# A change to a kernel

A Trainium2 kernel in Tile for eight cores. Each change is traced through the code before it is run; then its result is given, and at the end why.

## The inputs

From the reference program:

~~~python
kernel_name = 'mk_adj_resnorm_d4_adj_256_89f9fb'
~~~

The reference program's inputs, by name, type and shape, before any split over the cores:

~~~text
x: bfloat16 [16, 1024, 256]
adj: bfloat16 [16, 1024, 1024]
L0_gnn_W_q: bfloat16 [256, 256]
L0_gnn_W_k: bfloat16 [256, 256]
L0_gnn_W_v: bfloat16 [256, 256]
L0_gnn_W_e: bfloat16 [8, 1]
L0_gnn_W_o: bfloat16 [256, 256]
L1_gnn_gamma: bfloat16 [256]
L1_gnn_beta: bfloat16 [256]
L1_gnn_W_self: bfloat16 [256, 256]
L1_gnn_W_neigh: bfloat16 [256, 256]
L2_gnn_W_rel: bfloat16 [256, 256]
L2_gnn_b_rel: bfloat16 [256]
L2_gnn_W_root: bfloat16 [256, 256]
L2_gnn_ln_gamma: bfloat16 [256]
L2_gnn_ln_beta: bfloat16 [256]
L3_gnn_eps: bfloat16 [1]
L3_gnn_W1: bfloat16 [256, 512]
L3_gnn_b1: bfloat16 [512]
L3_gnn_W2: bfloat16 [512, 256]
L3_gnn_b2: bfloat16 [256]
~~~

## The kernel

This version passes the check below.

~~~python
from collections import deque
from contextlib import ExitStack
import concourse.bass as bass
from concourse import mybir
from concourse.masks import make_identity
from concourse.replica_groups import get_cc_xor_peer_info
BF = mybir.dt.bfloat16
F32 = mybir.dt.float32
I32 = mybir.dt.int32
ACT = mybir.ActivationFunctionType
ALU = mybir.AluOpType
PSUM = bass.MemoryType.PSUM
BIG = 1e30
EPS = 1e-5
SAFE = 1e25
NB, T, D, H, HD = 2, 8, 256, 8, 32
IB = 256
DVE_HEADS = ((), ())
def input_shard_spec():
    ax = ("core_a", "core_b", "hbm")
    return {"x": (ax, None, None), "adj": (ax, None, None)}
def kernel(tc, ins, outs):
    with ExitStack() as es:
        _body(tc, tc.nc, ins, outs, es)
def _body(tc, nc, ins, outs, es):
    nc.scalar.preload_act_table_set("natural_log_exp_and_others")
    const = es.enter_context(tc.tile_pool(name="const", bufs=1))
    sb = es.enter_context(tc.tile_pool(name="sb", bufs=2))
    small = es.enter_context(tc.tile_pool(name="small", bufs=4))
    ps_ = es.enter_context(tc.tile_pool(name="ps", bufs=1, space=PSUM))
    state = {"step": 0}
    aside = []
    def slot(tag, bufs):
        own = {"y": "as", "xh": "ap", "aT": "ap", "w": "am", "a": "apT", "xx": "an"}.get(tag, tag + "_b")
        return {"tag": own, "bufs": 1} if aside else {"tag": tag, "bufs": bufs}
    def bank(shape, dt, tag="mm"):
        if aside or state["step"] >= 100:
            tag = "sc"
        return ps_.tile(shape, dt, name=tag, tag=tag, bufs={"sc": 5, "mm": 3}[tag])
    xnat = [const.tile([128, T, D], BF, name=f"x0_{b}") for b in range(NB)]
    nat = {}
    def load_x(b):
        nc.sync.dma_start(out=xnat[b][:], in_=ins["x"][b].rearrange("(p t) f -> p t f", t=T))
    def load_adj(b, c):
        nat[b, c] = sb.tile([128, 2, 1024], BF, name="nat", tag="nat", bufs=3)
        nc.sync.dma_start(out=nat[b, c][:], in_=ins["adj"][b].rearrange("(p t) j -> p t j", t=T)[:, 2 * c : 2 * c + 2, :])
    def load_w(name, kt, cols, eng, temp=False):
        w = sb.tile([128, kt, cols], BF, name="P", tag="P", bufs=8) if temp else const.tile([128, kt, cols], BF, name="w_" + name)
        eng.dma_start(out=w[:], in_=ins[name].rearrange("(k p) o -> p k o", p=128))
        return w
    load_x(0)
    we_b = const.tile([128, H], BF, name="we_b")
    nc.scalar.dma_start(out=we_b[:], in_=ins["L0_gnn_W_e"].rearrange("h o -> (o h)").partition_broadcast(128))
    wk, wq = (load_w("L0_gnn_W_" + c, 2, D, nc.scalar, True) for c in "kq")
    load_adj(0, 0)
    wv = load_w("L0_gnn_W_v", 2, D, nc.scalar, True)
    load_adj(0, 1)
    wo = load_w("L0_gnn_W_o", 2, D, nc.sync, True)
    load_adj(0, 2)
    warm = sb.tile([128, 512], BF, name="P", tag="P", bufs=8)
    ident = const.tile([128, 128], BF, name="ident")
    make_identity(nc, ident[:])
    pow2 = const.tile([128, H], F32, name="pow2")
    for h in range(H):
        nc.gpsimd.memset(pow2[:, h : h + 1], float(1 << h))
    eps_t = const.tile([128, 1], F32, name="eps_t")
    nc.gpsimd.memset(eps_t[:], EPS)
    vx = [const.tile([128, T, H, HD + 1], BF, name=f"vx{b}") for b in range(NB)]
    for b in range(NB):
        nc.gpsimd.memset(vx[b][:, :, :, HD : HD + 1], 1.0)
    wef = const.tile([128, H], F32, name="wef")
    neg = const.tile([128, H], F32, name="neg")
    sgn = const.tile([128, H], F32, name="sgn")
    mask = const.tile([128, 1], F32, name="mask")
    maski = const.tile([128, 1], I32, name="maski")
    diag = const.tile([128, H, 128], BF, name="diag")
    def edge_weights():
        nc.vector.tensor_copy(out=wef[:], in_=we_b[:])
        nc.vector.tensor_scalar(out=neg[:], in0=wef[:], scalar1=0.0, scalar2=None, op0=ALU.is_lt)
        nc.vector.tensor_scalar(out=sgn[:], in0=neg[:], scalar1=-2.0, scalar2=1.0, op0=ALU.mult, op1=ALU.add)
        nc.vector.tensor_tensor(out=neg[:], in0=neg[:], in1=pow2[:], op=ALU.mult)
        nc.vector.reduce_sum(out=mask[:], in_=neg[:], axis=mybir.AxisListType.X)
        nc.vector.tensor_copy(out=maski[:], in_=mask[:])
        nc.vector.tensor_tensor(out=wef[:], in0=wef[:], in1=sgn[:], op=ALU.mult)
        nc.vector.tensor_scalar(out=wef[:], in0=wef[:], scalar1=1e-20, scalar2=None, op0=ALU.max)
        nc.vector.tensor_tensor(out=wef[:], in0=wef[:], in1=sgn[:], op=ALU.mult)
        for h in range(H):
            nc.vector.tensor_scalar(out=diag[:, h, :], in0=ident[:], scalar1=wef[:, h : h + 1], scalar2=None, op0=ALU.mult)
    def signs(eng, heads):
        v = eng.value_load(maski[0:1, 0:1], min_val=0, max_val=255)
        return {h: eng.snap((v >> h) & 1, min_val=0, max_val=1) for h in heads}
    wT = {}
    def w_transpose(nm, w, eng, tag="sc"):
        ps = bank([128, 2, D], BF, tag)
        for kt in range(2):
            for ot in range(2):
                nc.tensor.transpose(ps[:, kt, ot * 128 : (ot + 1) * 128], w[:, ot, kt * 128 : (kt + 1) * 128], ident[:])
        wT[nm] = const.tile([128, 2, D], BF, name=f"wT{nm}")
        eng(out=wT[nm][:], in_=ps[:])
    adjT = [const.tile([128, T, 1024], BF, name=f"adjT{b}") for b in range(NB)]
    qT = [const.tile([128, 2, 1024], BF, name=f"qT{b}") for b in range(NB)]
    kT = [const.tile([128, 2, 1024], BF, name=f"kT{b}") for b in range(NB)]
    s_in = [const.tile([128, T], F32, name=f"s_in{b}") for b in range(NB)]
    s_out = [const.tile([128, T], F32, name=f"s_out{b}") for b in range(NB)]
    apn = {}
    for b in range(NB):
        nc.gpsimd.memset(s_out[b][:], 0.0)
    xT = [None] * NB
    def cp(e, out, in_):
        (nc.scalar.copy if e == "A" else nc.vector.tensor_copy)(out=out, in_=in_)
    def x_transpose(b, tag, e):
        xT[b] = sb.tile([128, 2, 1024], BF, name="xT", tag="xT", bufs=1)
        for f in range(2):
            ps = bank([128, 1024], BF, tag)
            for t in range(T):
                nc.tensor.transpose(ps[:, t * 128 : (t + 1) * 128], xnat[b][:, t, f * 128 : (f + 1) * 128], ident[:])
            cp(e[f], xT[b][:, f, :], ps[:])
    def proj(b, nm, hg, ih, tag, e):
        dst = (qT if nm == "q" else kT)[b]
        ps = bank([128, 512], F32, tag)
        sl = slice(ih * 512, (ih + 1) * 512)
        for k in range(2):
            nc.tensor.matmul(ps[:], wT[nm][:, k, hg * 128 : (hg + 1) * 128], xT[b][:, k, sl], start=(k == 0), stop=(k == 1))
        if nm == "k":
            cp(e, dst[:, hg, sl], ps[:])
        elif e == "A":
            nc.scalar.mul(out=dst[:, hg, sl], in_=ps[:], mul=HD**-0.5)
        else:
            nc.vector.tensor_scalar(out=dst[:, hg, sl], in0=ps[:], scalar1=HD**-0.5, scalar2=None, op0=ALU.mult)
    def vproj(b, j2, tag, e):
        ps = bank([128, 2, D], F32, tag)
        for u in range(2):
            for k in range(2):
                jt = j2 * 2 + u
                nc.tensor.matmul(ps[:, u, :], xT[b][:, k, jt * 128 : (jt + 1) * 128], wT["v"][:, k, :], start=(k == 0), stop=(k == 1))
        cp(e, vx[b][:, j2 * 2 : j2 * 2 + 2, :, 0:HD], ps[:].rearrange("p u (h d) -> p u h d", d=HD))
    def adj_T(b, c, u, tag, e):
        ps = bank([128, T, 128], BF, tag)
        for tj in range(T):
            nc.tensor.transpose(ps[:, tj, :], nat[b, c][:, u, bass.DynSlice(tj, 128, T)], ident[:])
        t = 2 * c + u
        cp(e, adjT[b][:, :, t * 128 : (t + 1) * 128], ps[:])
    def adj_mask(b, c, u, pool_an):
        if u == 0:
            apn[b, c] = sb.tile([128, 2, T, IB], BF, name="apn", tag="apn", bufs=2)
        src = adjT[b][:, :, (2 * c + u) * 128 : (2 * c + u + 1) * 128]
        us = slice(u * 128, (u + 1) * 128)
        m = sb.tile([128, T, 128], BF, name="msk", tag="msk", bufs=2)
        nc.vector.tensor_scalar(out=m[:], in0=src, scalar1=0.0, scalar2=-BIG, op0=ALU.is_equal, op1=ALU.mult)
        nc.vector.tensor_tensor(out=apn[b, c][:, 0, :, us], in0=src, in1=m[:], op=ALU.add)
        (nc.gpsimd if pool_an else nc.vector).tensor_tensor(out=apn[b, c][:, 1, :, us], in0=src, in1=m[:], op=ALU.subtract)
    def pool_sum(dst, src, n, length):
        t = sb.tile([128, 1024], F32, name="tree", tag="tree", bufs=1)
        v = t[:, 0 : n * length // 2].rearrange("p (n l) -> p n l", n=n)
        half = length // 2
        nc.gpsimd.tensor_tensor(out=v, in0=src[:, :, 0:half], in1=src[:, :, half:length], op=ALU.add)
        while half > 2:
            half //= 2
            nc.gpsimd.tensor_tensor(out=v[:, :, 0:half], in0=v[:, :, 0:half], in1=v[:, :, half : 2 * half], op=ALU.add)
        nc.gpsimd.tensor_tensor(out=dst, in0=v[:, :, 0], in1=v[:, :, 1], op=ALU.add)
    def degrees(b, c):
        pool_sum(s_in[b][:, 2 * c : 2 * c + 2], nat[b, c][:], 2, 1024)
        z = small.tile([128, T], F32, name="dg", tag="dg")
        pool_sum(z[:], adjT[b][:, :, c * 256 : (c + 1) * 256], T, 256)
        nc.gpsimd.tensor_tensor(out=s_out[b][:], in0=z[:], in1=s_out[b][:], op=ALU.add)
    def inv_sqrt(dst, sg, n):
        z = small.tile([128, n], F32, name="z", tag=f"z{n}")
        nc.vector.tensor_scalar(out=z[:], in0=dst, scalar1=0.0, scalar2=None, op0=ALU.is_equal)
        nc.vector.tensor_tensor(out=dst, in0=dst, in1=z[:], op=ALU.add)
        nc.vector.tensor_scalar(out=z[:], in0=z[:], scalar1=-sg, scalar2=sg, op0=ALU.mult, op1=ALU.add)
        yield
        nc.scalar.activation(out=dst, in_=dst, func=ACT.Ln)
        nc.scalar.activation(out=dst, in_=dst, func=ACT.Exp, scale=-0.5)
        yield
        nc.vector.tensor_tensor(out=dst, in0=dst, in1=z[:], op=ALU.mult)
    att = {}
    ones = const.tile([128, 1], BF, name="ones")
    nc.gpsimd.memset(ones[:], 1.0)
    flag = const.tile([1, 1], I32, name="flag")
    rs = const.tile([128, NB, 4, 2, 2, 4], F32, name="rs")
    def attention(b):
        pend = deque()
        def av(n):
            while len(pend) > n:
                ib, hg, jp, r, p, acc = pend.popleft()
                for u in range(2):
                    for it in range(2):
                        first = jp == 0 and u == 0 and r == 0 and it == 0
                        last = jp == 3 and u == 1 and r == 3 and it == 1
                        if first:
                            acc.append(bank([128, 2, 4, HD + 1], F32, "mm"))
                        nc.tensor.matmul(acc[0][:, it, r, :], p[:, u, it * 128 : (it + 1) * 128], vx[b][:, jp * 2 + u, hg * 4 + r, :],
                                         start=first, stop=last, skip_group_check=True)
                if jp == 3 and r == 3:
                    w = rs[:, b, ib, hg, :, :]
                    nc.vector.reciprocal(out=w, in_=acc[0][:, :, :, HD])
                    nc.vector.tensor_tensor(out=att[b, ib][:, :, hg * 128 : (hg + 1) * 128].rearrange("p t (h d) -> p t h d", d=HD),
                                            in0=acc[0][:, :, :, 0:HD], in1=w.unsqueeze(3).to_broadcast([128, 2, 4, HD]), op=ALU.mult)
        for ib in range(4):
            isl = slice(ib * IB, (ib + 1) * IB)
            att[b, ib] = sb.tile([128, 2, D], BF, name="att", tag="att", bufs=3)
            for hg in range(2):
                acc = []
                for jp in range(4):
                    j0 = jp * 2
                    lag = len(pend)
                    sc = [None] * 4
                    def bias(r, sel):
                        return apn[b, ib][:, bass.ds(sel[hg * 4 + r], 1), j0 : j0 + 2, :].rearrange("p o j i -> p (o j) i")
                    for r in range(4):
                        sc[r] = bank([128, 2, IB], F32, "sc")
                        if r not in DVE_HEADS[b]:
                            nc.tensor.matmul(sc[r][:], diag[:, hg * 4 + r, :], bias(r, sel_pe), start=True, stop=False, skip_group_check=True)
                        if r < 3:
                            lag -= 1
                            av(max(lag, 2))
                    for u in range(2):
                        for r in range(4):
                            nc.tensor.matmul(sc[r][:, u, :], kT[b][32 * r : 32 * r + 32, hg, (j0 + u) * 128 : (j0 + u + 1) * 128],
                                             qT[b][32 * r : 32 * r + 32, hg, isl], start=(u == 0 and r in DVE_HEADS[b]), stop=(u == 1),
                                             tile_position=(32 * r, 0), skip_group_check=True)
                    av(2)
                    for r in range(4):
                        h = hg * 4 + r
                        if r in DVE_HEADS[b]:
                            nc.vector.scalar_tensor_tensor(out=sc[r][:], in0=bias(r, sel_dve), scalar=wef[:, h : h + 1], in1=sc[r][:], op0=ALU.mult, op1=ALU.add)
                    for r in range(4):
                        p = sb.tile([128, 2, IB], BF, name="P", tag="P", bufs=8)
                        nc.scalar.activation(out=p[:], in_=sc[r][:], func=ACT.Exp)
                        pend.append((ib, hg, jp, r, p, acc))
                    yield
        av(0)
        yield
    def ln(y, xo, xh=None):
        n = 2 if xh is None else 4
        st = small.tile([128, 2, 6], F32, name="st", **slot("st", 4))
        mv = small.tile([128, 2, 2], F32, name="mv", **slot("mv", 4))
        ve = small.tile([128, 4], F32, name="ve", **slot("ve", 4))
        nmr = small.tile([128, 2], F32, name="nmr", **slot("nmr", 4))
        for u in range(2):
            nc.vector.bn_stats(out=st[:, u, :], in_=y[:, u, :])
            nc.vector.bn_aggr(out=mv[:, u, :], in_=st[:, u, :])
        nc.vector.tensor_scalar(out=ve[:, 0:2], in0=mv[:, :, 1], scalar1=EPS, scalar2=None, op0=ALU.add)
        if xh is not None:
            nc.vector.reciprocal(out=ve[:, 2:4], in_=ve[:, 0:2])
            nc.vector.tensor_tensor(out=ve[:, 2:4], in0=ve[:, 2:4], in1=mv[:, :, 1], op=ALU.mult)
            nc.vector.tensor_scalar(out=ve[:, 2:4], in0=ve[:, 2:4], scalar1=EPS, scalar2=None, op0=ALU.add)
        yield
        nc.scalar.activation(out=ve[:, 0:n], in_=ve[:, 0:n], func=ACT.Ln)
        nc.scalar.activation(out=ve[:, 0:n], in_=ve[:, 0:n], func=ACT.Exp, scale=-0.5)
        yield
        nc.vector.scalar_tensor_tensor(out=nmr[:], in0=mv[:, :, 0], scalar=-1.0, in1=ve[:, 0:2], op0=ALU.mult, op1=ALU.mult)
        for u in range(2):
            nc.vector.tensor_scalar(out=xo[:, u, :], in0=y[:, u, :], scalar1=ve[:, u : u + 1], scalar2=nmr[:, u : u + 1], op0=ALU.mult, op1=ALU.add)
        if xh is not None:
            for u in range(2):
                nc.vector.tensor_scalar(out=xh[:, u, :], in0=xo[:, u, :], scalar1=ve[:, 2 + u : 3 + u], scalar2=None, op0=ALU.mult)
    class Lazy(dict):
        def __init__(self, tag, shape, bufs):
            self.tag, self.shape, self.bufs = tag, shape, bufs
        def __missing__(self, b):
            self[b] = sb.tile(self.shape, BF, name=self.tag, tag=self.tag, bufs=self.bufs)
            return self[b]
    xs = Lazy("xs", [128, T, D], 2)
    hT = Lazy("hT", [128, 2, 1024], 2)
    us = [Lazy("us", [128, T, D], 3) for _ in range(2)]
    W = {}
    done = set()
    chains = []
    def start(ch):
        next(ch)
        if aside:
            for _ in ch:
                pass
        else:
            chains.append(ch)
    def tsl(c):
        return slice(2 * c, 2 * c + 2)
    def new(tag, dt, bufs):
        return sb.tile([128, 2, D], dt, name=tag, **slot(tag, bufs))
    def to_T(b, c, src, g, be, e):
        ps = bank([128, 2, 256], BF)
        for f in range(2):
            for u in range(2):
                nc.tensor.transpose(ps[:, f, u * 128 : (u + 1) * 128], src[:, u, f * 128 : (f + 1) * 128], ident[:])
        for f in range(2):
            dst = hT[b][:, f, c * 256 : (c + 1) * 256]
            if e == "A":
                nc.scalar.activation(out=dst, in_=ps[:, f, :], func=ACT.Identity, scale=g[:, f : f + 1], bias=be[:, f : f + 1])
            else:
                nc.vector.tensor_scalar(out=dst, in0=ps[:, f, :], scalar1=g[:, f : f + 1], scalar2=be[:, f : f + 1], op0=ALU.mult, op1=ALU.add)
    def weight_mm(ps, b, c, w, start=True, stop=True):
        for u in range(2):
            t = 2 * c + u
            for k in range(2):
                nc.tensor.matmul(ps[:, u, :], hT[b][:, k, t * 128 : (t + 1) * 128], w[:, k, :], start=start and k == 0, stop=stop and k == 1)
    def post(b, c, again=False):
        ps = bank([128, 2, 256], BF)
        for f in range(2):
            for u in range(2):
                nc.tensor.transpose(ps[:, f, u * 128 : (u + 1) * 128], att[b, c][:, u, f * 128 : (f + 1) * 128], ident[:])
        aT = sb.tile([128, 2, 256], BF, name="aT", **slot("aT", 2))
        nc.vector.tensor_copy(out=aT[:], in_=ps[:])
        isq = iter((1, 2)) if again else inv_sqrt(s_in[b][:, 2 * c : 2 * c + 2], 1.0, 2)
        next(isq)
        yield -0.3
        ps = bank([128, 2, D], F32)
        for u in range(2):
            for k in range(2):
                nc.tensor.matmul(ps[:, u, :], aT[:, k, u * 128 : (u + 1) * 128], wT["o"][:, k, :], start=(k == 0), stop=(k == 1))
        y, xh = new("y", F32, 3), new("xh", BF, 3)
        nc.vector.tensor_tensor(out=y[:], in0=ps[:], in1=xnat[b][:, tsl(c), :], op=ALU.add)
        next(isq)
        l = ln(y, xs[b][:, tsl(c), :], xh)
        next(l)
        yield -0.55
        yield -0.01
        next(l)
        next(isq, None)
        yield -0.05
        next(l, None)
        yield -0.05
        to_T(b, c, xh, W["g1"], W["be1"], "D")
        yield -0.3
        yield -0.01
        ps = bank([128, 2, D], F32)
        weight_mm(ps, b, c, W["wn"])
        for u in range(2):
            t = 2 * c + u
            nc.vector.tensor_scalar(out=us[0][b][:, t, :], in0=ps[:, u, :], scalar1=s_in[b][:, t : t + 1], scalar2=None, op0=ALU.mult)
        done.add(("post", b, c))
        yield -0.55
    def out_of_range():
        n = NB * 64
        ok = small.tile([128, n], F32, name="ok", tag="ok", bufs=1)
        cnt = small.tile([128, 1], F32, name="cnt", tag="cnt", bufs=1)
        cntb = small.tile([128, 1], BF, name="cntb", tag="cntb", bufs=1)
        r = rs[:].rearrange("p n a b c d -> p (n a b c d)")
        nc.vector.tensor_scalar(out=ok[:], in0=r, scalar1=1.0 / SAFE, scalar2=None, op0=ALU.is_ge)
        nc.vector.scalar_tensor_tensor(out=ok[:], in0=r, scalar=SAFE, in1=ok[:], op0=ALU.is_le, op1=ALU.mult)
        nc.vector.reduce_sum(out=cnt[:], in_=ok[:], axis=mybir.AxisListType.X)
        nc.vector.tensor_copy(out=cntb[:], in_=cnt[:])
        for _ in range(4):
            yield -0.01
        ps = bank([128, 1], F32)
        nc.tensor.matmul(ps[0:1, :], cntb[:], ones[:], start=True, stop=True)
        nc.vector.tensor_scalar(out=flag[:], in0=ps[0:1, :], scalar1=128.0 * n - 0.5, scalar2=None, op0=ALU.is_lt)
    def exact_attention(b, c):
        att[b, c] = new("att", BF, 1)
        for u in range(2):
            t = 2 * c + u
            an = sb.tile([128, 1024], BF, name="an", tag="an", bufs=1)
            nc.sync.dma_start(out=an[:], in_=ins["adj"][b].rearrange("(p t) j -> p t j", t=T)[:, t, :])
            av = an[:].rearrange("p (q j) -> p j q", j=T)
            m = sb.tile([128, T, 128], BF, name="am", tag="am", bufs=1)
            nc.vector.tensor_scalar(out=m[:], in0=av, scalar1=0.0, scalar2=-BIG, op0=ALU.is_equal, op1=ALU.mult)
            for h in range(H):
                hg, r = h // 4, h % 4
                sc = sb.tile([128, T, 128], F32, name="as", tag="as", bufs=1)
                for jh in range(2):
                    ps = bank([128, 4, 128], F32, "sc")
                    nc.tensor.matmul(ps[:], qT[b][32 * r : 32 * r + 32, hg, t * 128 : (t + 1) * 128], kT[b][32 * r : 32 * r + 32, hg, jh * 512 : (jh + 1) * 512],
                                     start=True, stop=True, tile_position=(32 * r, 0))
                    sl = slice(4 * jh, 4 * jh + 4)
                    nc.vector.scalar_tensor_tensor(out=sc[:, sl, :], in0=av[:, sl, :], scalar=wef[:, h : h + 1], in1=ps[:], op0=ALU.mult, op1=ALU.add)
                nc.vector.tensor_tensor(out=sc[:], in0=sc[:], in1=m[:], op=ALU.add)
                mx = small.tile([128, 2], F32, name="mx", tag="mx")
                nc.vector.reduce_max(out=mx[:, 0:1], in_=sc[:].rearrange("p a b -> p (a b)"), axis=mybir.AxisListType.X)
                nc.vector.tensor_scalar(out=mx[:, 0:1], in0=mx[:, 0:1], scalar1=-1.0, scalar2=None, op0=ALU.mult)
                p = sb.tile([128, T, 128], BF, name="ap", tag="ap", bufs=1)
                nc.scalar.activation(out=p[:], in_=sc[:], func=ACT.Exp, bias=mx[:, 0:1], accum_out=mx[:, 1:2])
                nc.vector.reciprocal(out=mx[:, 1:2], in_=mx[:, 1:2])
                ps = bank([128, T, 128], BF, "sc")
                for jt in range(T):
                    nc.tensor.transpose(ps[:, jt, :], p[:, jt, :], ident[:])
                pT = sb.tile([128, T, 128], BF, name="apT", tag="apT", bufs=1)
                nc.vector.tensor_copy(out=pT[:], in_=ps[:])
                ps = bank([128, HD], F32, "sc")
                for jt in range(T):
                    nc.tensor.matmul(ps[:], pT[:, jt, :], vx[b][:, jt, h, 0:HD], start=(jt == 0), stop=(jt == T - 1))
                nc.vector.tensor_scalar(out=att[b, c][:, u, h * HD : (h + 1) * HD], in0=ps[:], scalar1=mx[:, 1:2], scalar2=None, op0=ALU.mult)
    def guard():
        bad = nc.values_load(flag[0:1, 0:1], min_val=0, max_val=1)
        with tc.If(bad > 0, preferred_fallthrough_block=False):
            aside.append(1)
            us[0][0] = us[0][1]
            for b in range(NB):
                for c in range(4):
                    exact_attention(b, c)
                    for _ in post(b, c, True):
                        pass
                for layer in (layer1, layer2) + ((layer3,) if b == 0 else ()):
                    for _ in layer(b):
                        pass
            aside.pop()
    def chain1(b, c, ps, w):
        for u in range(2):
            t = 2 * c + u
            nc.vector.scalar_tensor_tensor(out=w[:, u, :], in0=ps[:, u, :], scalar=s_out[b][:, t : t + 1], in1=w[:, u, :], op0=ALU.mult, op1=ALU.add)
        yield
        yield
        a = new("a", F32, 2)
        nc.scalar.activation(out=a[:], in_=w[:], func=ACT.Abs)
        nc.scalar.activation(out=a[:], in_=a[:], func=ACT.Exp, scale=-1.0)
        yield
        nc.scalar.activation(out=a[:], in_=a[:], func=ACT.Ln, bias=1.0)
        nc.vector.scalar_tensor_tensor(out=w[:], in0=w[:], scalar=0.0, in1=xs[b][:, tsl(c), :], op0=ALU.max, op1=ALU.add)
        yield
        y, xh = new("y", F32, 3), new("xh", BF, 3)
        nc.vector.tensor_tensor(out=y[:], in0=w[:], in1=a[:], op=ALU.add)
        l = ln(y, xs[b][:, tsl(c), :], xh)
        next(l)
        yield
        yield
        next(l)
        yield
        next(l, None)
        for _ in range(5 if b else 1):
            yield
        to_T(b, c, xh, W["g2"], W["be2"], "A")
        yield
        yield
        ps = bank([128, 2, D], F32)
        weight_mm(ps, b, c, W["wrel"])
        nc.scalar.copy(out=us[1][b][:, tsl(c), :], in_=ps[:])
        done.add(("l1", b, c))
    def chain2(b, c, ps):
        y, xx = new("y", F32, 3), new("xx", BF, 2)
        nc.vector.tensor_scalar(out=xx[:], in0=xs[b][:, tsl(c), :], scalar1=2.0, scalar2=None, op0=ALU.mult)
        nc.vector.scalar_tensor_tensor(out=y[:], in0=ps[:], scalar=0.0, in1=xx[:], op0=ALU.max, op1=ALU.add)
        l = ln(y, xs[b][:, tsl(c), :])
        next(l)
        yield
        yield
        next(l)
        yield
        next(l, None)
        done.add(("l2", b, c))
    def chain3(b, c, ps):
        y = new("y", F32, 3)
        nc.vector.tensor_tensor(out=y[:], in0=ps[:], in1=xs[b][:, tsl(c), :], op=ALU.add)
        l = ln(y, us[1][b][:, tsl(c), :])
        next(l)
        yield
        yield
        next(l)
        yield
        next(l, None)
        done.add(("l3", b, c))
        if b and ("l3", b, c ^ 1) in done:
            gather(b, [c & 2, c | 1])
    def all_done(*key):
        return all(key + (c,) in done for c in range(4))
    def layer1(b):
        ws = {}
        def product(c):
            ws[c] = new("w", F32, 4)
            ps = bank([128, 2, D], F32)
            weight_mm(ps, b, c, W["wsum"])
            nc.scalar.copy(out=ws[c][:], in_=ps[:])
        if not aside:
            for c in range(3):
                while ("post", b, c) not in done:
                    yield 0
                product(c)
                yield 0.55
        while not all_done("post", b):
            yield 0
        for c in range(4):
            if c not in ws:
                product(c)
                yield 0.55
            ps = bank([128, 2, D], F32)
            for u in range(2):
                t = 2 * c + u
                for jt in range(T):
                    nc.tensor.matmul(ps[:, u, :], adjT[b][:, jt, t * 128 : (t + 1) * 128], us[0][b][:, jt, :], start=(jt == 0), stop=(jt == T - 1))
                if u == 1:
                    start(chain1(b, c, ps, ws[c]))
                yield 1.05
    def layer2(b):
        for c in range(4):
            ps = bank([128, 2, D], F32)
            for u in range(2):
                t = 2 * c + u
                nc.tensor.matmul(ps[:, u, :], one_row[:], W["brel"][:], start=True, stop=False)
                for k in range(2):
                    nc.tensor.matmul(ps[:, u, :], hT[b][:, k, t * 128 : (t + 1) * 128], W["wroot"][:, k, :], start=False, stop=False)
                for jt in range(T):
                    nc.tensor.matmul(ps[:, u, :], adjT[b][:, jt, t * 128 : (t + 1) * 128], us[1][b][:, jt, :], start=False, stop=(jt == T - 1))
                if u == 1:
                    start(chain2(b, c, ps))
                yield 1.45
    hid, h3s = {}, {}
    def layer3(b):
        x3 = xs[b]
        if not aside:
            h3s[b] = sb.tile([128, 2, 1024], BF, name="h3", tag="xT", bufs=1)
        h3 = h3s[b]
        def agg(ih, f):
            ps = bank([128, 512], F32)
            for jt in range(T):
                nc.tensor.matmul(ps[:], x3[:, jt, f * 128 : (f + 1) * 128], adjT[b][:, jt, ih * 512 : (ih + 1) * 512], start=(jt == 0), stop=False)
                if jt == 3:
                    yield 1.05
            for u in range(4):
                nc.tensor.matmul(ps[:, u * 128 : (u + 1) * 128], x3[:, ih * 4 + u, f * 128 : (f + 1) * 128], W["eident"][:], start=False, stop=(u == 3))
            cp("AD"[f], h3[:, f, ih * 512 : (ih + 1) * 512], ps[:])
            yield 1.35
        def hidden(ih, m):
            if m == 0 and not aside:
                hid[0] = sb.tile([128, 4, 512], BF, name="hid", tag="hid", bufs=1)
            isl = slice(ih * 512, (ih + 1) * 512)
            ps = bank([128, 512], F32)
            for k in range(2):
                nc.tensor.matmul(ps[:], W["w1"][:, k, m * 128 : (m + 1) * 128], h3[:, k, isl], start=(k == 0), stop=(k == 1))
            if m % 2 == 0:
                nc.scalar.activation(out=hid[0][:, m, :], in_=ps[:], func=ACT.Relu, bias=W["b1"][:, m : m + 1])
            else:
                nc.vector.tensor_scalar(out=hid[0][:, m, :], in0=ps[:], scalar1=W["b1"][:, m : m + 1], scalar2=0.0, op0=ALU.add, op1=ALU.max)
        def final(c):
            ps = bank([128, 2, D], F32)
            for u in range(2):
                nc.tensor.matmul(ps[:, u, :], one_row[:], W["b2"][:], start=True, stop=False)
                for m in range(4):
                    nc.tensor.matmul(ps[:, u, :], hid[0][:, m, ((2 * c + u) % 4) * 128 : ((2 * c + u) % 4 + 1) * 128], W["w2"][:, m, :], start=False, stop=(m == 3))
            start(chain3(b, c, ps))
        for args in ((0, 0), (0, 1), (1, 0)):
            yield from agg(*args)
        for m in range(4):
            hidden(0, m)
            yield 0.55
        for c in range(2):
            final(c)
            yield 1.3
        yield from agg(1, 1)
        for m in range(4):
            hidden(1, m)
            yield 0.55
        for c in range(2, 4):
            final(c)
            yield 1.3
    def layers(b):
        if b == 0:
            while not all_done("post", b):
                yield 0
            isq = inv_sqrt(s_out[b][:], -1.0, T)
            next(isq)
            yield -0.05
            next(isq)
            yield -0.05
            next(isq, None)
        yield from layer1(b)
        while not all_done("l1", b):
            yield 0
        done.add(("start2", b))
        yield from layer2(b)
        while not (all_done("l2", b) and (b == 0 or all_done("l3", 0))):
            yield 0
        if b:
            guard()
            gather(0, [0, 1, 2, 3])
        yield from layer3(b)
    dst = outs[0].rearrange("(r b) (p t) f -> b r p t f", b=NB, t=T)
    land = nc.dram_tensor("land", [NB, 4, 8, 128, 2 * D], BF)
    E = mybir.EngineType
    cc = es.enter_context(tc.collective(replica_groups=[list(range(8))], shared_outs=[land[:]], sems=8))
    entered = []
    def gather(b, cs):
        own = slice(2 * cs[0], 2 * cs[-1] + 2)
        for arm in tc.SwitchCoreId([E.Pool, E.SP], n=128):
            rank = arm.logical % 8
            if rank:
                to = get_cc_xor_peer_info(arm.logical, rank)
                for c in cs:
                    cc.remote_dma(land[b, c, rank], us[1][b][:, tsl(c), :].rearrange("p t f -> p (t f)"), remote_sem=cc.sems[4 * b + c],
                                  pid=to.peer_pid, routing_id=to.peer_routing_id, dma_engine_mask=to.peer_dma_mask)
            else:
                nc.sync.dma_start(out=dst[b][0, :, own, :], in_=us[1][b][:, own, :])
                if not entered:
                    cc.wait_entry_barrier(synchronizes=[land[:]])
                inc = sum(bin(get_cc_xor_peer_info(arm.logical + r, r).peer_dma_mask).count("1") for r in range(1, 8))
                for c in cs:
                    cc.wait_inc(cc.sems[4 * b + c], inc, acquire=[land[b, c]])
                    nc.sync.dma_start(out=dst[b][1:8, :, tsl(c), :], in_=land[b, c, 1:8].rearrange("r p (t f) -> r p t f", f=D))
        entered.append(1)
    one_row = const.tile([128, 128], BF, name="one_row")
    def load_rest():
        load_x(1)
        W["wn"], W["ws"] = load_w("L1_gnn_W_neigh", 2, D, nc.gpsimd), load_w("L1_gnn_W_self", 2, D, nc.gpsimd)
        def load_vec(name, kt):
            v = const.tile([128, kt], BF, name="v_" + name)
            nc.gpsimd.dma_start(out=v[:], in_=ins[name].rearrange("(k p) -> p k", p=128))
            vf = const.tile([128, kt], F32, name="vf_" + name)
            nc.gpsimd.tensor_copy(out=vf[:], in_=v[:])
            return vf
        W["g1"], W["be1"] = load_vec("L1_gnn_gamma", 2), load_vec("L1_gnn_beta", 2)
        W["wsum"] = const.tile([128, 2, D], BF, name="wsum")
        nc.gpsimd.tensor_tensor(out=W["wsum"][:], in0=W["ws"][:], in1=W["wn"][:], op=ALU.add)
        W["wrel"], W["wroot"] = load_w("L2_gnn_W_rel", 2, D, nc.gpsimd), load_w("L2_gnn_W_root", 2, D, nc.gpsimd)
        W["w1"], W["w2"] = load_w("L3_gnn_W1", 2, 512, nc.gpsimd), load_w("L3_gnn_W2", 4, D, nc.gpsimd)
        W["g2"], W["be2"] = load_vec("L2_gnn_ln_gamma", 2), load_vec("L2_gnn_ln_beta", 2)
        W["b1"] = load_vec("L3_gnn_b1", 4)
        for key, name in (("b2", "L3_gnn_b2"), ("brel", "L2_gnn_b_rel")):
            W[key] = const.tile([128, D], BF, name=key)
            nc.gpsimd.memset(W[key][:], 0.0)
            nc.gpsimd.dma_start(out=W[key][0:1, :], in_=ins[name][:].unsqueeze(0))
        nc.gpsimd.memset(one_row[:], 0.0)
        nc.gpsimd.memset(one_row[0:1, :], 1.0)
        epsb = const.tile([128, 1], BF, name="epsb")
        nc.gpsimd.dma_start(out=epsb[:], in_=ins["L3_gnn_eps"][:].partition_broadcast(128))
        eps1 = const.tile([128, 1], F32, name="eps1")
        nc.gpsimd.tensor_scalar(out=eps1[:], in0=epsb[:], scalar1=1.0, scalar2=None, op0=ALU.add)
        W["eident"] = const.tile([128, 128], BF, name="eident")
        nc.gpsimd.tensor_scalar(out=W["eident"][:], in0=ident[:], scalar1=eps1[:], scalar2=None, op0=ALU.mult)
    E = mybir.EngineType
    order = ExitStack()
    order.enter_context(tc.manual_schedule(engines={E.PE, E.Activation, E.DVE, E.Pool}))
    nc.vector.memset(warm[:], 0.0)
    for _ in range(11):
        ps = bank([128, 512], F32, "mm")
        nc.tensor.matmul(ps[:], warm[:, 0:128], warm[:], start=True, stop=True)
    edge_weights()
    x_transpose(0, "sc", "DD")
    for u in range(2):
        adj_T(0, 0, u, "sc", "A")
    for u in range(2):
        adj_mask(0, 0, u, False)
    w_transpose("k", wk, nc.scalar.copy, "mm")
    w_transpose("q", wq, nc.scalar.copy, "mm")
    proj(0, "k", 0, 0, "mm", "A")
    proj(0, "q", 0, 0, "mm", "A")
    w_transpose("v", wv, nc.scalar.copy, "mm")
    sel_pe = signs(nc.tensor, range(H))
    dve_h = set(DVE_HEADS[0]) | set(DVE_HEADS[1])
    sel_dve = signs(nc.vector, [h for h in range(H) if h % 4 in dve_h]) if dve_h else {}
    degrees(0, 0)
    load_rest()
    load_adj(0, 3)
    def after(step, gen):
        while state["step"] < step:
            yield 0
        yield from gen
    def unit(cost, fn, *a):
        fn(*a)
        yield cost
    def prep_chunk(b, c):
        for u in range(2):
            adj_T(b, c, u, "mm", "D")
            yield 0.55
            adj_mask(b, c, u, b == 1 and c > 0)
            if u:
                degrees(b, c)
                n = 4 * b + c + 3
                if n < 8:
                    load_adj(n // 4, n % 4)
            yield 0.05
    def rest0():
        for a in (("v", 0), ("k", 0, 1), ("v", 1), ("k", 1, 0), ("q", 1, 0), ("v", 2), ("v", 3), ("k", 1, 1)):
            if a[0] == "v":
                yield from unit(0.55, vproj, 0, a[1], "mm", "D")
            else:
                yield from unit(0.55, proj, 0, *a, "mm", "D")
        yield from unit(0.55, proj, 0, "q", 0, 1, "mm", "D")
        yield from unit(0.55, proj, 0, "q", 1, 1, "mm", "D")
        yield from unit(0.3, w_transpose, "o", wo, nc.vector.tensor_copy, "mm")
    def prep_x1():
        yield from unit(1.05, x_transpose, 1, "mm", "DD")
        for nm in "kq":
            for hg in range(2):
                for ih in range(2):
                    yield from unit(0.55, proj, 1, nm, hg, ih, "mm", "D")
        for j2 in range(4):
            yield from unit(0.55, vproj, 1, j2, "mm", "D")
    tasks = [after(8 * (4 * b + c - 1), prep_chunk(b, c)) for b in range(NB) for c in range(4) if b + c]
    tasks.insert(0, rest0())
    tasks += [after(8 * (4 * b + c + 1) + 2, post(b, c)) for b in range(NB) for c in range(4)]
    tasks += [after(6, prep_x1()), layers(0)]
    def tick(budget):
        for ch in list(chains):
            if next(ch, "end") == "end":
                chains.remove(ch)
        left = budget
        for t in list(tasks):
            while left > 0:
                c = next(t, None)
                if c is None:
                    tasks.remove(t)
                    break
                left -= abs(c)
                if c <= 0:
                    break
        return left
    credit = 0.5
    for b in range(NB):
        for g, _ in enumerate(attention(b)):
            state["step"] = 32 * b + min(g + 1, 32)
            credit = min(credit + (1.25 if state["step"] <= 7 else (0.7, 1.3)[b]), 1.6)
            credit = tick(credit)
    state["step"] = 100
    for _ in inv_sqrt(s_out[1][:], -1.0, T):
        pass
    order.close()
    with tc.manual_schedule(engines={E.PE}):
        low = tasks[-1]
        top = layers(1)
        tasks.insert(0, out_of_range())
        tasks.append(top)
        n = 0
        while tasks or chains:
            n += ("start2", 1) in done
            if all_done("post", 1):
                head = low if n % 3 else top
                tasks.sort(key=lambda t: t is not head)
            tick(0.5)
~~~

## The check

Each version is built for the chip and then run in the instruction-level simulator with its race detector on. The run must end, and the outputs must be finite and agree with the reference within bounds. A version can fail by a data race, a semaphore race, a deadlock, NaN or inf, wrong values, a read of memory that it has not written, or a refusal by the build. The simulator fills memory that was never written with NaN and refuses most reads of bytes that still belong to an earlier tile. Tile gives a tile its slot at its first write; tiles of one tag take their slots in the order in which the code first writes them, while other ready work may be reordered; a deadlock over slots is found when the kernel is built.

## Change 1, to the kernel above

~~~diff
--- before.py
+++ after.py
@@ -36,7 +36,7 @@
     def bank(shape, dt, tag="mm"):
         if aside or state["step"] >= 100:
             tag = "sc"
-        return ps_.tile(shape, dt, name=tag, tag=tag, bufs={"sc": 5, "mm": 3}[tag])
+        return ps_.tile(shape, dt, name=tag, tag=tag, bufs={"sc": 6, "mm": 2}[tag])
     xnat = [const.tile([128, T, D], BF, name=f"x0_{b}") for b in range(NB)]
     nat = {}
     def load_x(b):
~~~

### Trace

1. The diff has one hunk, the dict in `bank`. Tag `sc` goes from 5 to 6 bufs and tag `mm` from 3 to 2. The PSUM pool `ps` is the only thing touched. No shape, index, semaphore or SBUF tag changes.

2. Does the pool still fit? 6 + 2 = 8 banks, as 5 + 3 was. The largest tiles are `[128, 2, 256]` F32 and `[128, 1024]` BF, 2048 bytes per partition; `[128, 2, 4, 33]` F32 is 1056. Each takes one bank. The Trainium skill's PSUM page gives 8 banks of 2 KiB per partition, so space closes.

3. Does the prologue need three `mm` banks at once? The warm-up tiles are each written by one matmul. `w_transpose` and `proj` fill a tile and copy it out inside the same call. PE may wait for the copy, but the copy needs only matmuls already issued. Two banks suffice there.

4. Who keeps an `mm` bank for long? In `av`, `acc.append(bank([128, 2, 4, HD + 1], F32, "mm"))` opens at `jp == 0`. It closes after the DVE `reciprocal` and `tensor_tensor` at `jp == 3 and r == 3`. That spans about four attention steps, and `yield` falls between them. With the lag of two, the last two probabilities of a group are consumed in the next group's first step, just before its new `acc` opens. So at essentially every tick once attention is under way, one `acc` is open and its remaining matmuls lie in later steps. That leaves one `mm` bank where there were two.

5. Does any task hold a bank across a yield? `post`, `to_T`, `proj`, `vproj` and `adj_T` do not: each issues its evacuation before yielding. `layer1` does: `ps = bank(...)` precedes `for u in range(2)`, and `yield 1.05` comes after u=0, before the u=1 matmuls and before `start(chain1(...))` reads `ps`. `layer2` does the same with `yield 1.45`; `agg` in `layer3` yields at `jt == 3`.

6. Do these run while `acc` is open and the tag is still `mm`? `layers(0)` is in `tasks` before attention. `post(0, 3)` starts at step 34 and needs eight resumes, so it ends at about step 41. Two `inv_sqrt` yields follow, then `layer1(0)` begins near step 43 or 44. `bank` moves to `sc` only at step 100, after attention(1). About twenty ticks of roughly 1.3 credit remain. `layer1` costs 4 × 0.55 + 8 × 1.05 = 10.6, so its aggregates and at least some of `layer2` lie among these steps.

7. Is the held state met by another `mm` request? `layers(0)` is last in `tasks`; chains and the posts and preps come earlier in every tick. A tick with left 1.3 can issue u=0 (left 0.25), then u=1 (left -0.8). The next starts with 0.5, issues u=0 of the next c and stops at -0.55. So ticks do end with `ps` half written. Requests in this window include `post(1, 0)` from 42, `prep_chunk(1, 3)` at 48 (two `adj_T`), `post(1, 1)` from 50 and `post(1, 2)` from 58. Each post takes banks on resumes 1, 2, 6 and 8; each `chain1` later takes two. In `layer2` a cost of 1.45 exceeds the income of 1.3, so about one half is issued per tick, and resumes 1 and 2 of a post, on neighbouring ticks, would then hit the held state on one of them. The exact credit at each tick is not carried through here, but escaping every request is very unlikely.

8. What follows when they meet? `acc` has one bank, the layer's `ps` the other. The post's transpose is next in PE order and waits for a bank. `ps` is released only after its u=1 matmuls, and `acc` only after its later matmuls and DVE reads; both are behind that transpose. `manual_schedule(engines={E.PE, ...})` fixes PE order, so nothing passes it. With three banks the third served the transpose and its copy; with two there is a cycle.

9. Does the sixth `sc` bank relieve this? No: the stuck request bears tag `mm`, and without `offset=` slots are shared only within a tag. After step 100 everything takes `sc`, but PE never gets there. The exact-attention branch also uses `sc` only and is not affected.

10. The forecast is a slot cycle found while building: two `mm` banks held by `acc` and a half-written layer product, and a third tile requested between them on PE. No earlier fault appears; race or value faults would need the build to finish.

Verdict before the run: it deadlocks (chance of passing: 4 in 100).

### Result

The version deadlocked.

~~~text
concourse.bass_interp.DeadlockException: Deadlock detected!
Tile mm_3223 (needed by I-3224, InstMatmult from kernel.py::296) is waiting for a slot of tag 'mm' (without tag= or offset=, a tile's tag is its name) of pool 'ps' (bufs=2); all of that tag's slots are held by mm_2958, mm_3156.
If the tiles on a line above must be live at the same time, raise bufs= for their tag or give some of them another tag.
Core 0, ins I-3225, InstMatmult from kernel.py::296 deadlocked waiting for instruction I-3224, InstMatmult from kernel.py::296 to start in instruction I-3225
Core 0, ins I-3226, InstMatmult from kernel.py::296 deadlocked waiting for instruction I-3225, InstMatmult from kernel.py::296 to start in instruction I-3226
Core 0, ins I-3229, InstTensorScalarPtr from kernel.py::330 deadlocked waiting for instruction I-3225, InstMatmult from kernel.py::296 to complete in instruction I-3229
Core 0, ins I-3229, InstTensorScalarPtr from kernel.py::330 deadlocked waiting for instruction I-3227, InstMatmult from kernel.py::296 to complete in instruction I-3229
Core 0, ins I-3230, InstTensorScalarPtr from kernel.py::330 deadlocked waiting for instruction I-3229, InstTensorScalarPtr from kernel.py::330 to start in instruction I-3230
Core 0, ins I-3232, InstMatmult from kernel.py::213 deadlocked waiting for instruction I-3227, InstMatmult from kernel.py::296 to start in instruction I-3232
Core 0, ins I-3233, InstMatmult from kernel.py::192 deadlocked waiting for inst
~~~

## Trying a fix

Steps 5 and 8 found the cycle. `mm_3223`, needed by I-3224 in `weight_mm` for the last product of `post`, is refused by `mm_2958` and `mm_3156`, likely `acc` and a half-written layer tile. The repair must move tiles held over a `yield` out of `mm`; `sc` gained a bank.

~~~diff
--- before.py
+++ after.py
@@ -471,5 +471,5 @@
                 product(c)
                 yield 0.55
-            ps = bank([128, 2, D], F32)
+            ps = bank([128, 2, D], F32, "sc")
             for u in range(2):
                 t = 2 * c + u
@@ -481,5 +481,5 @@
     def layer2(b):
         for c in range(4):
-            ps = bank([128, 2, D], F32)
+            ps = bank([128, 2, D], F32, "sc")
             for u in range(2):
                 t = 2 * c + u
@@ -499,5 +499,5 @@
         h3 = h3s[b]
         def agg(ih, f):
-            ps = bank([128, 512], F32)
+            ps = bank([128, 512], F32, "sc")
             for jt in range(T):
                 nc.tensor.matmul(ps[:], x3[:, jt, f * 128 : (f + 1) * 128], adjT[b][:, jt, ih * 512 : (ih + 1) * 512], start=(jt == 0), stop=False)
~~~

Only `acc` then keeps an `mm` bank over a yield, so the second bank serves requests whose evacuation is issued before the next one. Before step 100 only `layers(0)` can hold one `sc` bank; five remain for the four score tiles, whose `Exp` is issued each step. The total stays eight banks, and the tail already used `sc`. The remaining risk is an overlooked holder or a changed order exposing another dependency, which seems small. Chance of passing: 93 in 100.

The patched version passed the check.

The run confirms that the three moves together cure the deadlock for the check, with the 6 and 2 split kept; it was not run on a chip. It proves no hunk alone, nor who held the banks. The cause's "must move tiles held over a `yield` out of `mm`" is too strong: `acc` stays there, and issuing both halves before the `yield` could serve too. While a layer half is held, the added `sc` bank is lent to it.

## Why change 1 failed

Tiles live together need separate slots of their tag, as the message says, and under `manual_schedule` on PE a request cannot let the holders' later matmuls pass it. Before the change the third `mm` slot protected the mid-product `yield` lines: one slot for `acc`, one for the layer's `ps`, one for requests copied out before the next.

On a chip. The build stops while the instructions are being ordered, so no program exists and nothing reaches a chip.

The trace in hindsight. Steps 4 to 8 decided it: a long-lived `acc`, a layer `ps` held across a yield, a third request between them.

Step 4 is false in "consumed in the next group's first step". Six entries stand at a step's start and four are popped, so that step takes r=2, 3 of `jp` 2 and r=0, 1 of `jp` 3; the last two go in its second step. `acc` still lives about four steps.

Step 8 is false in "The post's transpose is next in PE order": four matmuls of one line followed by two `InstTensorScalarPtr` fit the `wn` product, resume 8 of step 7's own list.

The credit walk that step 7 left unfinished was not needed: the build showed that a request meets two held slots, and the patched version, which takes the layer products out of `mm`, passed.

To carry over. When a PSUM tag loses a slot under a manual engine order, count the tiles of that tag held across each yield, and add the most tiles that any one task requesting the tag between the holders' matmuls holds at once (one for the `mm` requests here, four for the score tiles of `sc`).
